# A change to a kernel

A Trainium2 kernel in raw Bass. Each change is traced through the code before it is run; then its result is given, and at the end why.

## The inputs

From the reference program:

~~~python
kernel_name = 'mk_gnn_preln_d2_gnn_r64_6399ad'
_drawn_inputs = setup_inputs
def setup_inputs(seed: int=0):
    np.random.seed(seed)
    _w = jnp.asarray
    def _rec_inputs():
        import jax
        import jax.numpy as jnp
        _gk = jax.random.key(seed)
        x = -0.0008691 + 1 * jax.random.normal(jax.random.fold_in(_gk, 1), (100000, 128), jnp.float32)
        _s = jax.random.randint(jax.random.fold_in(_gk, 2), (12500,), 0, 100000, jnp.int32)
        _d = jax.random.randint(jax.random.fold_in(_gk, 3), (12500,), 0, 100000, jnp.int32)
        _loop = jnp.arange(100000, dtype=jnp.int32)
        src = jnp.concatenate([_s, _d, _loop])
        dst = jnp.concatenate([_d, _s, _loop])
        _o = jnp.argsort(dst, stable=True)
        src = src[_o]
        dst = dst[_o]
        return (x, src, dst)
    x, src, dst = _rec_inputs()
    def _L0_gnn_setup():
        import jax, jax.numpy as jnp
        import numpy as np
        N = 10000
        E = 10000
        D_IN = 128
        D_OUT = 128
        key = jax.random.key(seed)
        k1, k2, k3, k4, k5, k6 = jax.random.split(key, 6)
        x = jax.random.normal(k1, (N, D_IN), dtype=jnp.float32)
        edge_index = jax.random.randint(k2, (2, E), 0, N, dtype=jnp.int64)
        s = 1.0 / np.sqrt(D_IN)
        W_self = jax.random.uniform(k3, (D_OUT, D_IN), jnp.float32, -s, s)
        b_self = jax.random.uniform(k4, (D_OUT,), jnp.float32, -s, s)
        W_neigh = jax.random.uniform(k5, (D_OUT, D_IN), jnp.float32, -s, s)
        b_neigh = jax.random.uniform(k6, (D_OUT,), jnp.float32, -s, s)
        return {'x': x, 'edge_index': edge_index, 'W_self': W_self, 'b_self': b_self, 'W_neigh': W_neigh, 'b_neigh': b_neigh}
    _L0_gnn_all = _L0_gnn_setup()
    _L0_gnn_in = {k: v for k, v in _L0_gnn_all.items() if k in ('W_self', 'b_self', 'W_neigh', 'b_neigh')}
    del _L0_gnn_all
    def _L1_gnn_setup():
        import jax, jax.numpy as jnp
        import numpy as np
        N_NODES = 100000
        N_EDGES = 9375
        D_FEAT = 128
        key = jax.random.key(seed)
        k1, k2 = jax.random.split(key)
        x = jax.random.normal(k1, (N_NODES, D_FEAT), dtype=jnp.float32)
        edge_index = jax.random.randint(k2, (2, N_EDGES), 0, N_NODES, dtype=jnp.int64)
        return {'x': x, 'edge_index': edge_index}
    _L1_gnn_all = _L1_gnn_setup()
    _L1_gnn_in = {k: v for k, v in _L1_gnn_all.items() if k in ()}
    del _L1_gnn_all
    return {'x': x, 'src': src, 'dst': dst, 'L0_gnn_W_self': _L0_gnn_in['W_self'], 'L0_gnn_b_self': _L0_gnn_in['b_self'], 'L0_gnn_W_neigh': _L0_gnn_in['W_neigh'], 'L0_gnn_b_neigh': _L0_gnn_in['b_neigh']}
def setup_inputs(seed=0):
    import zlib
    import numpy as np
    out = dict(_drawn_inputs(seed))
    spreads = {}
    factors = {}
    for name, (base, spread) in spreads.items():
        noise = np.random.default_rng([zlib.crc32(name.encode()), seed]).standard_normal(out[name].shape)
        drawn = base * np.exp(spread * noise) if base else spread * noise
        out[name] = jnp.asarray(drawn.astype(out[name].dtype))
    for name, factor in factors.items():
        out[name] = (out[name] * factor).astype(out[name].dtype)
    return out
~~~

## The kernel

This version passes the check below. Parts that the changes do not touch are left out, as marked.

~~~python
from contextlib import ExitStack
import concourse.bass as bass
from concourse import mybir
f32 = mybir.dt.float32
bf16 = mybir.dt.bfloat16
i32 = mybir.dt.int32
ALU = mybir.AluOpType
ACT = mybir.ActivationFunctionType
AX = mybir.AxisListType
P = 128
D = 128
BT = 8
GT = 4
QUADS = 4
PARTS = 4
# ... lines 16 to 18 left out
XW = 132
# ... lines 20 to 22 left out
HR = (2, 4)
HT = 5
# ... lines 25 to 48 left out
def gnn(nc, x, src, dst, w_self, b_self, w_neigh, b_neigh, samples, pairs, out, loops):
# ... lines 50 to 62 left out
    GROUP_BLOCKS = TP // BT
# ... lines 64 to 71 left out
    COUNTS, SCRATCH, TOTALS = 2 * P, 2 * P + BT, 2 * P + BT + PARTS * GROUP_BLOCKS
# ... lines 73 to 80 left out
        before = len(range(s, NB, RING[0])) if l else 0
# ... lines 82 to 103 left out
        for off in range(-GATHER_AHEAD, RING[l]):
# ... lines 105 to 108 left out
        for off in range(ITERS[l] * RING[l], NB + LAG[0]):
# ... lines 110 to 120 left out
    def tiles(g):
        return [(a, k, 2 * g + a + QUADS * k) for a in range(2) for k in range(2)]
# ... lines 123 to 130 left out
    x1_table = nc.dram_tensor("x1_table", (N, XW), f32, kind="Internal").ap()
    sum_out = nc.dram_tensor("sum_out", (N, XW), f32, kind="Internal").ap()
    sum_in = nc.dram_tensor("sum_in", (N, XW), f32, kind="Internal").ap()
    ctx = ExitStack()
    with ctx:
# ... lines 136 to 143 left out
        quarters = sb("quarters", [P, QUADS], bf16)
# ... lines 145 to 150 left out
        bpart = sb("bpart", [1, 3, GT, D], bf16)
        bias3 = sb("bias3", [P, GT * D], bf16)
# ... lines 153 to 165 left out
        win = sb("win", [TP, TB, 2 * WIN], i32)
        mark = sb("mark", [TP, 3, LOOKED])
        wd = sb("wd", [TP, LOOKED])
        codes = sb("codes", [TP, TB, SLOTS])
        codes4 = sb("codes4", [TP, PARTS, P])
        of_quad = sb("of_quad", [TP, BT])
        of_block = sb("of_block", [TP, GROUP_BLOCKS])
        codeT = sb("codeT", [P, PARTS, GROUP_BLOCKS], i32)
        decoded = sb("decoded", [P, 4, PARTS, GROUP_BLOCKS], i32)
        picked = sb("picked", [P, 3, PARTS, GROUP_BLOCKS])
        joint = sb("joint", [P, 2, GROUP_BLOCKS])
        fillrow = sb("fillrow", [P, DRAWS, NB])
        iota_2 = sb("iota_2", [P, PARTS, P])
        dli = sb("dli", [TP, TB, SLOTS], i32)
        upto = sb("upto", [TP, TB, SLOTS])
        again = sb("again", [TP, TB, SLOTS])
        roots = sb("roots", [TP, TB, SLOTS])
        ones_row = sb("ones_row", [TP, TB * SLOTS])
        work = sb("work", [P, TB * EC])
        SRC = sb("SRC", [P, DRAWS, NB + max(LOT)], i32)
        DL = sb("DL", [P, PARTS, NB])
        DISL = sb("DISL", [P, DRAWS, NB])
        both = sb("both", [P, 2, NB])
        SLOT = ROWS * XW
        X = sb("X", [P, max(RING), SLOT])
        late = X[:, EARLY:max(RING), :].rearrange("p s c -> p (s c)")
        assert 3 * EC + 3 * NT <= (max(RING) - EARLY) * SLOT
        en = late[0:ER, 0:EC].bitcast(i32)
        part = late[0:ER, EC:3 * EC].bitcast(i32).rearrange("p (k c) -> p k c", k=2)
        starts, passed, hot = (late[:, 3 * EC + NT * k:3 * EC + NT * (k + 1)] for k in range(3))
        IDX = sb("IDX", [P, max(RING), DRAWS], i32)
        ST = sb("ST", [P, max(RING), ROWS + 1, 3])
        sd = sb("sd", [P, max(RING), ROWS])
        rstd = sb("rstd", [P, max(RING), ROWS])
        scale = sb("scale", [P, max(RING), ROWS])
        factor = sb("factor", [P, max(RING), ROWS])
        shift = sb("shift", [P, max(RING), ROWS])
        KEPT = (ROWS, DRAWS)
        HW = [HR[l] * KEPT[l] * D for l in range(2)]
        H = [work[:, 0:HW[l]].rearrange("p (a b c) -> p a b c", a=HR[l], b=KEPT[l]) for l in range(2)]
# ... lines 206 to 212 stand in the diff
        aT = area[:, cuts[2]:cuts[3]].rearrange("p (a b c) -> p a b c", a=2, b=2)
        Y = [area[:, 0:HR[l] * BT * (XW, D)[l]].rearrange("p (a b) -> p a b", a=HR[l]) for l in range(2)]
        PADDED = -(-EC // P) * P
        of_edges = area[:, 0:9 * PADDED // 2].bitcast(bf16).rearrange("p (k c) -> p k c", k=9)
        digits = of_edges[:, 0:6, :].rearrange("p (e k) c -> p e k c", e=2)
        facts = of_edges[:, 6:9, :]
        diag = sb("diag", [P, CHECKS, P])
        sums = sb("sums", [P, CHECKS])
        checks = sb("checks", [P, CHECKS, 2])
        rowsum = sb("rowsum", [P, CHECKS])
        rowint = sb("rowint", [P, CHECKS, 2], i32)
        verdict = sb("verdict", [1, 4, CHECKS])
        bad = sb("bad", [1, 1])
        flag = sb("flag", [1, 1], i32)
        rc = sb("rc", [P, HT, BT])
        def own(l, s):
            w = (D, XW)[l]
            return X[:, s, 0:BT * w].rearrange("p (j d) -> p j d", j=BT)
        def got(s):
            return X[:, s, BT * XW:ROWS * XW].rearrange("p (k d) -> p k d", k=DRAWS)
        def row(l, s, r):
            return own(l, s)[:, r, 0:D] if r < BT else got(s)[:, r - BT, 0:D]
        def made(l, y):
            return Y[l][:, y, :].rearrange("p (j d) -> p j d", j=BT)
        g_at = [0]
        def gen(w, dt=f32):
            v = work[:, g_at[0]:g_at[0] + w]
            g_at[0] += w
            assert g_at[0] <= TB * EC
            return v if dt is f32 else v.bitcast(dt)
        g_rows, g_acc, g_msg, g_new, g_own, g_in, g_y = (gen(XW) for _ in range(7))
        g_diag, g_same, g_h, g_hT, g_aT, g_bs, g_bn, g_t1, g_t2 = (gen(P) for _ in range(9))
        g_zero = gen(BT * XW)
        g_keyf, g_sd, g_rs, g_one = (gen(1) for _ in range(4))
        g_idx = gen(2, i32)
        g_st = gen(6)
        g_mv = gen(2)
        g_c = gen(4)
        p_T = ps("p_T", [P, QUADS, 512])
        p_O = [ps(f"p_O{k}", [P, GT * P]) for k in range(4)]
        p_s, p_n = p_O[0:2], p_O[2:4]
        counts = p_T[:, QUADS - 1, COUNTS:COUNTS + BT]
        scratch = p_T[:, QUADS - 1, SCRATCH:TOTALS].rearrange("p (k n) -> p k n", k=PARTS)
        totals = p_T[0:1, QUADS - 1, TOTALS:TOTALS + 2 * CHECKS]
        def out0(off, g):
# ... lines 258 to 264 stand in the diff
        def product(m):
            return p_O[2 + m // 4][:, P * (m % 4):P * (m % 4) + P]
        s_samples = sem("samples_loaded")
        s_edges = sem("edges_loaded")
        s_part = sem("digit_cut")
        s_w = sem("weights_loaded")
        s_const = sem("consts_ready")
        s_dve = sem("dve_order")
        s_hot = sem("sample_rows_marked")
        s_found = sem("sample_rows_found")
        s_ptr = sem("pointers_ready")
        s_win = [sem(f"window_gathered{g}") for g in range(TB)]
        s_wT = sem("weights_transposed")
        s_wcopied = sem("weights_copied")
        s_facts = sem("edge_facts_ready")
        s_digits = sem("digits_ready")
        s_prod = sem("check_products_ready")
        s_prod_read = sem("check_products_read")
        s_codes = sem("codes_spread")
        s_codeT = sem("codes_turned")
        s_coded = sem("codes_copied")
        s_bpart = sem("bias_parts_ready")
        s_bias = sem("bias_placed")
        s_tab = sem("group_tables_ready")
        s_pad = sem("table_end_cleared")
        s_half = sem("half_of_products_done")
        s_sums = sem("row_sums_ready")
        s_total = sem("totals_ready")
        s_total_read = sem("totals_read")
        s_flag = sem("flag_ready")
        s_blank = sem("bias_rows_blank")
        x_loaded = [sem(f"x_loaded{s}") for s in range(max(RING))]
        gathered = [sem(f"gathered{s}") for s in range(max(RING))]
        stored = [[sem(f"stored{l}_{s}") for s in range(HR[l])] for l in range(2)]
        idx_staged = [sem(f"idx_staged{l}") for l in range(2)]
        idx_seen = [sem(f"idx_seen{l}") for l in range(2)]
        st_ready = [sem(f"st_ready{l}") for l in range(2)]
        sd_ready = [sem(f"sd_ready{l}") for l in range(2)]
        inverted = [sem(f"roots_inverted{l}") for l in range(2)]
        factored = sem("link_factors_ready")
# ... lines 305 to 311 left out
        hT_ps = sem("hT_in_psum")
        aT_ps = sem("aT_in_psum")
        hT_sb = sem("hT_in_sbuf")
        aT_sb = sem("aT_in_sbuf")
# ... lines 316 to 319 left out
        prod_ready = [sem(f"products_ready{g}") for g in range(2)]
# ... lines 321 to 334 left out
        def _(sp):
# ... lines 336 to 343 left out
            def load(l, turn, off):
                i, s, _ = place(l, turn, off)
                source, w = ((x, D), (x1_table, XW))[l]
# ... lines 347 to 349 left out
            def store(l, turn, off):
                i, s, _ = place(l, turn, off)
                target, w = ((x1_table, XW), (out, D))[l]
# ... lines 353 to 387 left out
            def general():
# ... lines 389 to 394 left out
                for r, source, sums, target, w in ((2, x, sum_out, x1_table, XW), (4, x1_table, sum_in, out, D)):
                    sp.wait_ge(gs["put"][r - 1], 16 * EC)
                    def tile(n, r0):
                        v = D if r == 2 else XW
# ... lines 399 to 411 left out
        def _(pool):
# ... lines 413 to 494 left out
            def factors(turn, off, n):
# ... lines 496 to 505 left out
                of_own = X[:, s:s + n, 0:BT * XW].rearrange("p n (j d) -> p n j d", j=BT)[:, :, :, D]
                of_got = X[:, s:s + n, BT * XW:ROWS * XW].rearrange("p n (k d) -> p n k d", k=DRAWS)[:, :, :, D]
# ... lines 508 to 522 left out
            def gathers(l, turn, off):
# ... lines 524 to 529 left out
                table, w = ((x, D), (x1_table, XW))[l]
# ... lines 531 to 541 left out
            def general():
                pool.wait_ge(g_zeroed, 16 * 2 * NB)
                for r, table, sums in ((0, x, sum_out), (1, None, sum_in), (3, x1_table, sum_in)):
                    if r == 3:
                        pool.wait_ge(gs["put"][2], 16 * NG)
                    def lot(c):
                        pool.wait_ge(gs["idx"][r], c + 1)
                        pool.sem_inc(idx_seen[0], 1)
                        if table is not None:
                            w = D if r == 0 else XW
# ... lines 552 to 571 left out
        def _(act):
# ... lines 573 to 576 left out
            def take_lot(m):
# ... lines 578 to 582 left out
                else:
                    c = slice(GROUP_BLOCKS * (m - TB), GROUP_BLOCKS * (m - TB) + GROUP_BLOCKS)
                    nc.scalar.copy(DISL[:, :, c], scratch[:, 0:DRAWS, :]).then_inc(s_coded, 1)
            act.wait_ge(s_wT, 2)
            nc.scalar.copy(wsT[:, :], p_O[2][:, 0:D])
            nc.scalar.copy(wnT[:, :], p_O[2][:, D:2 * D]).then_inc(s_wcopied, 1)
            digit(0)
            digit(1)
            take_lot(0)
            for n in range(2, 2 * len(CUTS)):
                digit(n)
            def root0(turn, off):
                i, s, _ = place(0, turn, off)
                act.wait_ge(st_ready[0], i + 1)
                nc.scalar.activation(sd[:, s, :], ST[:, s, 0:ROWS, 2], ACT.Sqrt, bias=eps[:, 0:1], scale=1.0 / D
                                     ).then_inc(sd_ready[0], 1)
            def roots1(turn, off, n):
                i, s, _ = place(1, turn, off)
                act.wait_ge(st_ready[1], i + n)
                nc.scalar.activation(sd[:, s:s + n, :], ST[:, s:s + n, 0:ROWS, 2], ACT.Sqrt, bias=eps[:, 0:1],
                                     scale=1.0 / D).then_inc(sd_ready[1], 1)
            def normalise(l, turn, off, rows):
                i, s, _ = place(l, turn, off)
                y = off % HR[l]
                if rows[0] == 0:
                    act.wait_ge(norm_ready[l], lots(turn, off) if l else i + 1)
                    if not first(i, HR[l]):
                        act.wait_ge((aT_ps, agg_ready)[l], i - HR[l] + 1)
                        if l == 1:
                            act.wait_ge(y_ready, i - HR[1] + 1)
                if l == 1 and first(i, HR[1]) and i == 2:
                    act.wait_ge(s_open, 1)
                for r in rows:
                    if l == 0:
                        o = H[0][:, y, r, :]
                    elif r >= BT:
                        o = H[1][:, y, r - BT, :]
                    else:
                        o = outs1[y][r % 2][:, P * (r // 2):P * (r // 2) + P]
                    last = nc.scalar.activation(o, row(l, s, r), ACT.Relu,
# ... lines 623 to 639 stand in the diff
                if not first(i, HR[0]):
                    act.wait_ge(stored[0][off % HR[0]], stores_before(0, turn, off) * 16)
                nc.scalar.activation(made(0, off % HR[0])[:, :, D], rc[:, off % HT, :], ACT.Sqrt).then_inc(dis_ready, 1)
            def step0(turn, off):
                starting = off < len(START_AHEAD)
                if not starting:
# ... lines 646 to 653 stand in the diff
                    for i in due(off, ROOT_AHEAD):
                        root0(turn, i)
                if there(0, turn, off + 1):
                    normalise(0, turn, off + 1, range(0, MID))
                if off == RUNS_AT + 4:
# ... lines 659 to 666 stand in the diff
                    act.wait_ge(s_total, 1)
                    nc.scalar.copy(verdict[0:1, 0:2, :], totals.rearrange("p (a b) -> p b a", b=2)).then_inc(s_total_read, 1)
                if there(0, turn, off + 1):
                    normalise(0, turn, off + 1, range(MID, ROWS if not own_rows(off + 1) else ROWS - 1))
            def step1(turn, off):
                if there(1, turn, off + 1):
                    normalise(1, turn, off + 1, range(0, MID1))
                if together(turn, off + 2):
                    roots1(turn, off + 2, together(turn, off + 2))
                if there(1, turn, off + 1):
                    normalise(1, turn, off + 1, range(MID1, ROWS - by_pool(off + 1)))
            schedule(0, act, step0)
            def fast():
                schedule(1, act, step1)
            def general():
                for r, n in ((0, EC), (2, NG), (3, EC)):
                    def root_of(c):
                        act.wait_ge(gs["var"][r], c + 1)
                        nc.scalar.activation(g_sd, g_mv[:, 1:2], ACT.Sqrt, bias=eps[:, 0:1]).then_inc(gs["sd"][r], 1)
                        if r == 2:
                            act.wait_ge(gs["diag"][r], c + 1)
                            nc.scalar.activation(g_c[:, 2:3], g_c[:, 1:2], ACT.Sqrt).then_inc(gs["keys"][r], 1)
                    root_of(0)
                    with act.Fori(1, n) as c:
                        root_of(c)
            either(act, fast, general)
        @block.tensor
        def _(pe):
            def turn_lot(m):
                pe.wait_ge(s_codes, m + 1)
                if m > 0:
                    pe.wait_ge(s_coded, m)
                for k in range(PARTS):
                    to = k if m < TB else min(k, DRAWS - 1)
                    last = nc.tensor.matmul(scratch[:, to, :], codes4[:, k, :], of_block[:, :], start=(to == k),
                                            stop=(m < TB or k != DRAWS - 1), skip_group_check=True)
                last.then_inc(s_codeT, 1)
            pe.wait_ge(s_const, 5)
            pe.wait_ge(s_w, 64)
            nc.tensor.transpose(p_O[2][:, 0:D], wraw[:, 0, :], ident[:, :]).then_inc(s_wT, 1)
            nc.tensor.transpose(p_O[2][:, D:2 * D], wraw[:, 1, :], ident[:, :]).then_inc(s_wT, 1)
            pe.wait_ge(s_hot, 1)
            for b in range(TB):
                last = nc.tensor.matmul(found(b), hot[:, TP * b:TP * b + TP], S8f[:, :], start=True, stop=True)
                if b in (LOOKUPS[0][-1], TB - 1):
                    last.then_inc(s_found, 1)
            turn_lot(0)
            pe.wait_ge(s_facts, 2)
            pe.wait_ge(s_digits, 2 * len(CUTS))
            pe.wait_ge(s_wcopied, 1)
            pairs_of = [(facts[:, 0, :], None), (facts[:, 1, :], facts[:, 2, :])]
            pairs_of += [(digits[:, 0, f, :], digits[:, 1, g, :]) for f, g in PRODUCTS]
            for m, (left, right) in enumerate(pairs_of):
                for c in range(0, PADDED, P):
                    other = ones3[:, :] if right is None else right[:, c:c + P]
                    last = nc.tensor.matmul(product(m), left[:, c:c + P], other, start=(c == 0), stop=(c == PADDED - P))
            last.then_inc(s_prod, 1)
            pe.wait_ge(s_bias, 48)
# ... lines 725 to 731 stand in the diff
                    pe.wait_ge(s_total_read, 1)
                for a, k, j in tiles(g):
                    last = nc.tensor.matmul(p_T[:, 2 * g + a, P * k:P * k + P], H[0][:, off % HR[0], j, :], ident[:, :],
                                            start=(k == 0), stop=False, is_transpose=True, skip_group_check=True)
                last.then_inc(hT_ps, 1)
            def aggregate(turn, off):
                i, _, _ = place(0, turn, off)
                p = off % HR[0]
                pe.wait_ge(h_ready[0], 2 * i + 2)
# ... lines 741 to 747 stand in the diff
                        c = slice(P * k, P * k + P) if k < DRAWS - 1 else slice(0, 2 * P)
                        part_of = SEL[0][of, p, k, :] if k < DRAWS - 1 else SEL[0][of, p, k:PARTS, :].rearrange("p a n -> p (a n)")
                        nc.tensor.matmul(p_T[:, q, c], H[0][of, p, BT + k, :], part_of, start=False,
                                         stop=(k == DRAWS - 1), skip_group_check=True)
                if lot_at(off) is not None:
                    turn_lot(lot_at(off))
                if off == SUM_AT:
                    pe.wait_ge(s_sums, 1)
                    nc.tensor.matmul(totals, ones[:, 0:1], checks[:, :, :].rearrange("p a b -> p (a b)"),
                                     start=True, stop=True, skip_group_check=True).then_inc(s_total, 1)
                for k in range(PARTS):
                    c = slice(QUADS * (k % 2), QUADS * (k % 2) + QUADS)
                    nc.tensor.matmul(counts[:, c], SEL_high[:, p, k, :, 1], quarters[:, :], start=(k == 0), stop=False,
                                     skip_group_check=True)
                last = nc.tensor.matmul(counts, ones3[:, :], parts1[:, :], start=False, stop=True,
                                        skip_group_check=True)
                last.then_inc(aT_ps, 1)
            def neighbours(turn, off, g):
                i, _, _ = place(0, turn, off)
                if not first(i, 2):
# ... lines 768 to 774 stand in the diff
                                            start=(c == 0), stop=False, skip_group_check=True)
                last.then_inc(n_ready[g], 1)
            def selves(turn, off, g):
                i, _, _ = place(0, turn, off)
                pe.wait_ge(n_scaled[g], i + 1)
                nc.tensor.matmul(out0(off, g)[:, :], ones3[:, :], bias3[:, :], start=False, stop=False,
                                 skip_group_check=True)
                for j in range(GT):
                    c = slice(P * j, P * j + P)
                    last = nc.tensor.matmul(out0(off, g)[:, c], hT[:, off % HT, g, c], wsT[:, :],
                                            start=False, stop=(j == GT - 1), skip_group_check=True)
                last.then_inc(prod_ready[g], 1)
            def step0(turn, off):
                this, last, before = (there(0, turn, off - k) for k in range(3))
                if this:
                    pe.wait_ge(h_ready[0], 2 * place(0, turn, off)[0] + 1)
                    transpose_h(turn, off, 0)
                    transpose_h(turn, off, 1)
                if last:
                    neighbours(turn, off - 1, 0)
                if before:
                    selves(turn, off - 2, 0)
                if this:
                    aggregate(turn, off)
                if last:
                    neighbours(turn, off - 1, 1)
                if before:
                    selves(turn, off - 2, 1)
            def step1(turn, off):
                i, _, _ = place(1, turn, off)
                this, last = there(1, turn, off), there(1, turn, off - 1)
                if this:
                    if by_pool(off):
                        pe.wait_ge(row_ready, pool_rows(turn, off))
                    pe.wait_ge(h_ready[1], 2 * i + 2)
                    pe.wait_ge(sel_ready[1], i + 1)
                if last:
                    pe.wait_ge(s_half, i)
                ends = [None, None]
                for draw, part_of, col in ((0, 0, 0), (1, 1, 2), (2, 2, 0), (2, 3, 2)):
# ... lines 815 to 829 left out
            def fast():
                pe.wait_ge(s_coded, 2 * TB)
                for q in range(QUADS):
                    last = nc.tensor.matmul(p_T[:, q, :], ones3[:, :], bias3[:, :], start=True, stop=True)
                last.then_inc(s_open, 1)
                schedule(1, pe, step1)
            def general():
# ... lines 837 to 840 left out
                                 start=True, stop=True).then_inc(g_ord, 1)
                for r in (0, 1, 3):
                    def lot(c):
                        pe.wait_ge(gs["diag"][r], c + 1)
                        nc.tensor.matmul(p_T[0:ER, 2, 0:ER], ones[0:ER, 0:ER], g_diag[0:ER, 0:ER],
                                         start=True, stop=True).then_inc(gs["keys"][r], 1)
                        pe.wait_ge(gs["same"][r], c + 1)
                        pe.wait_ge(gs["msg"][r], c + 1)
                        nc.tensor.matmul(p_s[0][0:ER, 0:XW], g_same[0:ER, 0:ER], g_msg[0:ER, :],
                                         start=True, stop=True).then_inc(gs["sum"][r], 1)
                    if r == 0:
                        pe.wait_ge(g_ord, 2)
                    lot(0)
                    with pe.Fori(1, EC) as c:
                        lot(c)
                    if r != 1:
                        continue
                    def tile(n):
                        pe.wait_ge(gs["msg"][2], n + 1)
                        nc.tensor.transpose(p_T[:, 0, 0:P], g_h, ident[:, :])
                        nc.tensor.transpose(p_T[:, 1, 0:P], g_own[:, 0:D], ident[:, :]).then_inc(gs["tT"][2], 1)
                        pe.wait_ge(gs["tS"][2], n + 1)
                        nc.tensor.matmul(p_s[0][:, 0:D], g_hT, wsT[:, :], start=True, stop=True)
                        nc.tensor.matmul(p_s[1][:, 0:D], g_aT, wnT[:, :], start=True, stop=True
                                         ).then_inc(gs["prod"][2], 1)
                    tile(0)
                    with pe.Fori(1, NG) as n:
                        tile(n)
            either(pe, fast, general)
        @block.vector
        def _(dve):
            steps = [0, None]
            V = nc.vector
            def wait_steps(step=None):
                step = steps[0] if step is None else step
                dve.wait_ge(s_dve, step if steps[1] is None else steps[1] + step)
            def counted(ins):
                steps[0] += 1
                ins.then_inc(s_dve, 1)
                return steps[0]
            def done(ins):
                wait_steps(counted(ins))
            V.memset(ones3[:, :], 1.0)
            V.memset(of_edges[:, :, EC:PADDED], 0.0).then_inc(s_facts, 1)
            dve.wait_ge(s_samples, 16)
            V.tensor_copy(S8f[:, 0:PER], S8[:, 0:PER])
            done(V.tensor_copy(next8[:, :], S8[:, PER:PER + 1]))
            dve.wait_ge(s_const, 3)
            done(V.tensor_scalar(passed, starts, S8f[:, 0:1], None, ALU.is_gt))
            V.scalar_tensor_tensor(hot, starts, next8[:, 0:1], passed, ALU.is_le, ALU.mult).then_inc(s_hot, 1)
            V.tensor_scalar(end[:, :], start[:, :], float(P), None, ALU.add)
            V.memset(eps[:, :], EPS)
            V.memset(bias3[:, :], 0.0).then_inc(s_blank, 1)
            def point(n):
                c = slice(LOOKUPS[n][0], LOOKUPS[n][-1] + 1)
                dve.wait_ge(s_found, n + 1)
                for b in LOOKUPS[n]:
                    last = V.tensor_scalar(seen[:, :], found(b)[:, 0:PER], start[:, b:b + 1], None, ALU.is_lt, ALU.add,
                                           accum_out=cnt_in[:, b:b + 1])
                    if b != LOOKUPS[n][-1]:
                        done(last)
                done(last)
                for b in LOOKUPS[n]:
                    last = V.scalar_tensor_tensor(ptr_f[:, b:b + 1], cnt_in[:, b:b + 1], -1.0, found(b)[:, PER:PER + 1],
                                                  ALU.add, ALU.add)
                done(last)
                done(V.tensor_scalar(ptr_f[:, c], ptr_f[:, c], 0.0, LAST_SAMPLE, ALU.max, ALU.min))
                V.tensor_scalar(ptr_i[:, c], ptr_f[:, c], float(2 * SAMPLE), None, ALU.mult).then_inc(s_ptr, 1)
            def cut_digit(n):
                e, k = divmod(n, len(CUTS))
                if n >= 2:
                    dve.wait_ge(s_digits, n - 1)
                V.tensor_scalar(part[:, n % 2, :], (es, ed)[e][:, :], CUTS[k], 63, ALU.arith_shift_right,
                                ALU.bitwise_and).then_inc(s_part, 1)
            def compare_edges():
                V.tensor_tensor(facts[:, 0, 0:EC], ed[:, :], en[:, :], ALU.is_gt)
                V.tensor_tensor(facts[:, 1, 0:EC], ed[:, :], en[:, :], ALU.not_equal)
                V.tensor_tensor(facts[:, 2, 0:EC], ed[:, :], es[:, :], ALU.is_equal).then_inc(s_facts, 1)
            def marks(b, half=None):
                w = win[:, b, :].rearrange("p (n k) -> p n k", k=2)
                if half != 1:
                    dve.wait_ge(s_win[b], 16)
                    V.tensor_tensor(mark[:, 0, :], w[:, 0:LOOKED, 0], w[:, 0:LOOKED, 1], ALU.is_equal)
                    done(V.tensor_tensor(mark[:, 1, :], w[:, 0:LOOKED, 0], w[:, 1:LOOKED + 1, 0], ALU.not_equal))
                if half != 0:
                    done(V.tensor_tensor(mark[:, 2, :], mark[:, 0, :], mark[:, 1, :], ALU.mult))
# ... lines 927 to 937 left out
            def spread(m, values):
                if m > 0:
                    dve.wait_ge(s_codeT, m)
                for k in range(PARTS):
                    of = (slice(0, HALF), slice(0, HALF), slice(HALF, SLOTS), slice(SLOTS - 1, HALF - 1, -1))[k]
                    c = slice(QUADS * (k % 2), QUADS * (k % 2) + QUADS)
                    last = V.scalar_tensor_tensor(
                        codes4[:, k, :].rearrange("p (q n) -> p q n", q=QUADS),
                        values[:, of].rearrange("p (a n) -> p a n", a=1).to_broadcast([TP, QUADS, HALF]), 0.0,
                        of_quad[:, c].rearrange("p (q a) -> p q a", a=1).to_broadcast([TP, QUADS, HALF]), ALU.max, ALU.mult)
# ... lines 948 to 973 left out
            def split_bias():
                dve.wait_ge(s_w, 64)
                done(V.tensor_tensor(bsum[0:1, 0, :], brow[0:1, 0, :], brow[0:1, 1, :], ALU.add))
                for k in range(3):
                    a, b = bsum[0:1, k % 2, :], bsum[0:1, (k + 1) % 2, :]
                    V.tensor_copy(bpart[0:1, k, :, :], a.rearrange("p (j d) -> p j d", j=1).to_broadcast([1, GT, D])
# ... lines 980 to 1036 left out
            def beside(k):
                for g, at in BEGIN.items():
                    r = k - at
                    if r in (0, 1):
                        marks(g, r)
                    if r == 2:
                        code_links(g)
                    if 3 <= r < 11:
                        draw(g, r - 3)
                    if r == 10:
                        spread(g, codes[:, g, :])
                    if r in (12, 13, 14):
                        decode(g, r - 12)
                if k == -4:
                    marks(1)
                if k == -3:
                    code_links(1)
                    draw(1, 0)
                if -2 <= k <= 0:
                    draw(1, 2 * k + 5)
                    draw(1, 2 * k + 6)
                if k == 1:
                    draw(1, 7)
                    spread(1, codes[:, 1, :])
                if k == 3:
                    decode(1)
                if k == -1:
                    read_products()
                if k == 4:
                    add_products()
                if k == 0:
                    for s in range(HR[0]):
                        V.memset(made(0, s)[:, :, D:XW], 0.0)
                if k == COUNT_AT:
                    count_full()
                if k == COUNT_AT + 1:
                    cut_sums()
                if k == SUM_AT + 2:
                    read_totals()
                    judge()
                if k >= RUNS_AT:
# ... lines 1078 to 1084 stand in the diff
            V.tensor_reduce(of_quad[:, :], ident[0:TP, 0:TP].rearrange("p (n j) -> p j n", j=BT), AX.X, ALU.add)
            done(V.tensor_reduce(of_block[:, :], ident[0:TP, 0:TP].rearrange("p (n j) -> p n j", j=BT), AX.X, ALU.add))
            dve.wait_ge(s_edges, 48)
            cut_digit(0)
            cut_digit(1)
            marks(0)
            code_links(0)
            for r in range(SLOTS // 8):
                draw(0, r)
            spread(0, codes[:, 0, :])
            cut_digit(2)
            dve.wait_ge(s_const, 6)
            decode(0)
            V.memset(SRC[:, :, NB:], 0).then_inc(s_pad, 1)
            for n in range(3, 2 * len(CUTS)):
                cut_digit(n)
            compare_edges()
            V.memset(parts1[:, :], 1.0 / P)
            V.memset(ones[:, :], 1.0)
            V.memset(ones_row[:, :], 1.0)
            V.memset(rowsum[:, :], 0.0)
            V.memset(verdict[0:1, 3, :], 0.0)
            done(V.memset(verdict[0:1, 2, :], 0.0))
            V.memset(verdict[0:1, 2, 1:2], float(loops))
            done(V.memset(quarters[:, :], 0.0))
            for q in range(QUADS):
                last = V.memset(quarters[HALF * q:HALF * q + HALF, q:q + 1], 1.0)
            done(last)
            split_bias()
            def stats(l, turn, off):
                i, s, uses = place(l, turn, off)
                if l == 1:
                    uses = uses + len(range(s, NB, RING[0]))
                dve.wait_ge(x_loaded[s], uses * 16)
                for r in range(0, ROWS, 2):
                    if r == BT:
                        dve.wait_ge(gathered[s], landed(l, s, turn, off))
                    if r + 1 < ROWS:
                        two = own(l, s)[:, r:r + 2, 0:D] if r < BT else got(s)[:, r - BT:r - BT + 2, 0:D]
                        of = two.rearrange("p r c -> p c r")
# ... lines 1125 to 1135 left out
                V.reciprocal(rstd[:, s:s + n, 0:ROWS], sd[:, s:s + n, 0:ROWS]).then_inc(inverted[1], 1)
            def select(l, turn, off):
                i, s, _ = place(l, turn, off)
                if not first(i, HR[l]):
                    dve.wait_ge((aT_ps, agg_ready)[l], i - HR[l] + 1)
                if l == 0:
                    dve.wait_ge(s_tab, group_of(i) + 1)
                V.tensor_tensor(SEL[l][:, off % HR[l], :, :],
                                iota_2[:, :, :], DL[:, :, bass.ds(i, 1)].to_broadcast([P, PARTS, P]),
                                ALU.is_equal).then_inc(sel_ready[l], 1)
            def scales1(turn, off, n):
                i, s, _ = place(1, turn, off)
                dve.wait_ge(factored, lots(turn, off))
                dve.wait_ge(inverted[1], lots(turn, off))
                V.tensor_tensor(scale[:, s:s + n, 0:ROWS], rstd[:, s:s + n, 0:ROWS], factor[:, s:s + n, 0:ROWS], ALU.mult
                                ).then_inc(scale_made, 1)
            def shifts0(turn, off):
                i, s, _ = place(0, turn, off)
                dve.wait_ge(inverted[0], i + 1)
                V.scalar_tensor_tensor(shift[:, s, :], ST[:, s, 0:ROWS, 1], -1.0, scale[:, s, :], ALU.mult, ALU.mult
                                       ).then_inc(norm_ready[0], 1)
            def shifts1(turn, off, n):
                i, s, _ = place(1, turn, off)
                dve.wait_ge(scale_made, lots(turn, off))
                V.scalar_tensor_tensor(shift[:, s:s + n, 0:ROWS], ST[:, s:s + n, 0:ROWS, 1], -1.0,
                                       scale[:, s:s + n, 0:ROWS], ALU.mult, ALU.mult).then_inc(norm_ready[1], 1)
            def scaled(turn, off, g):
                i, _, _ = place(0, turn, off)
                dve.wait_ge(counts_read, i + 1)
                dve.wait_ge(n_ready[g], i + 1)
                bank = out0(off, g)[:, :].rearrange("p (a k b) -> p a k b", a=2, k=2)
                by = of_half(rc[:, off % HT, :].rearrange("p (a b) -> p a b", b=1).to_broadcast([P, BT, P]), g)
                V.tensor_tensor(bank, bank, by, ALU.mult).then_inc(n_scaled[g], 1)
            def added(turn, off, g):
                i, s, _ = place(0, turn, off)
                y = off % HR[0]
                if g == 0 and not first(i, HR[0]):
                    dve.wait_ge(stored[0][y], stores_before(0, turn, off) * 16)
                dve.wait_ge(prod_ready[g], i + 1)
                V.tensor_tensor(of_half(made(0, y)[:, :, 0:D], g), out0(off, g)[:, :].rearrange("p (a k b) -> p a k b", a=2, k=2),
# ... lines 1176 to 1182 stand in the diff
            def finish1(turn, off, g):
                i, s, _ = place(1, turn, off)
                y = off % HR[1]
                if g == 0:
                    if first(i, HR[1]):
                        for k in range(HR[0]):
                            dve.wait_ge(stored[0][k], 16 * len(range(k, NB, HR[0])))
                    else:
                        dve.wait_ge(stored[1][y], stores_before(1, turn, off) * 16)
                    dve.wait_ge(agg_ready, i + 1)
                last = V.scalar_tensor_tensor(made(1, y)[:, g:BT:2, :], outs1[y][g][:, :].rearrange("p (a b) -> p a b", a=GT),
                                              0.0, own(1, s)[:, g:BT:2, 0:D], ALU.max, ALU.add)
                if g == 1:
                    last.then_inc(y_ready, 1)
            def step0(turn, off):
                this, last, before = (there(0, turn, off - k) for k in range(1, 4))
                if last:
                    scaled(turn, off - 2, 1)
                if before:
                    added(turn, off - 3, 0)
                if this:
                    inverse_counts(turn, off - 1)
                starting = off < len(START_AHEAD)
                if not starting:
                    beside(off)
                for i in due(off, STATS_AHEAD):
                    stats(0, turn, i)
                if before:
                    added(turn, off - 3, 1)
                if starting:
                    for i in due(off, ROOT_AHEAD):
                        inverse0(turn, i)
                for i in due(off, SHIFT_AHEAD):
                    shifts0(turn, i)
                if this:
                    scaled(turn, off - 1, 0)
                if there(0, turn, off + 1):
                    select(0, turn, off + 1)
                if starting:
                    beside(off)
# ... lines 1223 to 1243 left out
            def general():
# ... lines 1245 to 1271 left out
                def lot(r, c):
# ... lines 1273 to 1280 left out
                    V.tensor_scalar(g_same[0:ER, 0:ER], p_T[0:ER, 2, 0:ER], g_keyf[0:ER, :], None, ALU.is_equal
# ... lines 1282 to 1289 left out
                    V.tensor_tensor(g_new[0:ER, :], p_s[0][0:ER, 0:XW], g_acc[0:ER, :], ALU.add
                                    ).then_inc(gs["new"][r], 1)
                    dve.wait_ge(gs["put"][r], 16 * c + 16)
                def tile(r, n):
# ... lines 1294 to 1304 left out
                    V.tensor_copy(g_hT, p_T[:, 0, 0:P])
                    V.tensor_copy(g_aT, p_T[:, 1, 0:P]).then_inc(gs["tS"][r], 1)
# ... lines 1307 to 1349 left out
    both = _np.zeros((reach, 2), dst.dtype)
# ... lines 1351 to 1362 left out
~~~

## The check

Each version is built for the chip and then run in the instruction-level simulator with its race detector on. The run must end, and the outputs must be finite and agree with the reference within bounds. A version can fail by a data race, a semaphore race, a deadlock, NaN or inf, wrong values, a read of memory that it has not written, or a refusal by the build. The simulator fills memory that was never written with NaN and refuses most reads of bytes that still belong to an earlier tile. The race detector takes semaphore waits and drains, with what follows from them, as order. Queue order serves between TensorE's matmuls and transposes, except in the row-tile case below; on another engine it does not order a compute instruction's write after an earlier compute instruction's read, whatever the distance. It also counts as data races, when nothing orders them, two engines on one PSUM bank and 32-partition quadrant, reads included; two matmuls from different row tiles of one tiling mode into one bank and quadrant; and two Pool instructions in which different Q7 cores both read or both write the same 16 partitions, the cores being counted from each operand's start partition. A wait on an engine's compute instruction covers its earlier compute instructions. Most reads of SBUF or PSUM bytes last written under another tensor's name are refused, padding included.

## Change 1, to the kernel above

~~~diff
--- before.py
+++ after.py
@@ -206,7 +206,7 @@
         SW = [HR[l] * PARTS * P for l in range(2)]
         SEL = [work[:, HW[l]:HW[l] + SW[l]].rearrange("p (a b c) -> p a b c", a=HR[l], b=PARTS) for l in range(2)]
         SEL_high = work[:, HW[0]:HW[0] + SW[0]].bitcast(bf16).rearrange("p (a b c h) -> p a b c h", a=HR[0], b=PARTS, h=2)
-        sizes = (HR[0] * BT * XW, HT * 2 * GT * P, 2 * 2 * (GT * P + 2 * BT))
+        sizes = (HR[0] * BT * XW, HT * 2 * GT * P, 2 * 2 * 2 * (2 * P + BT))
         area = sb("area", [P, max(sum(sizes), 9 * (EC + P) // 2)])
         cuts = [sum(sizes[:k]) for k in range(4)]
         hT = area[:, cuts[1]:cuts[2]].rearrange("p (a b c) -> p a b c", a=HT, b=2)
@@ -258,7 +258,7 @@
             return p_O[2 * (off % 2) + g]
         outs1 = ((p_O[0], p_O[1]), (p_O[2], p_O[3]), (p_T[:, 0, :], p_T[:, 1, :]), (p_T[:, 2, :], p_T[:, 3, :]))
         def summed(off, g):
-            return aT[:, off % 2, g, 0:GT * P + 2 * BT * g].rearrange("p (a c) -> p a c", a=2)
+            return aT[:, off % 2, g, :].rearrange("p (a c) -> p a c", a=2)
         def found(b):
             bank, at = (p_T[:, 0, :], b) if b in LOOKUPS[0] else (p_O[(b - 2) // 4], (b - 2) % 4)
             return bank[0:TP, (PER + 1) * at:(PER + 1) * (at + 1)]
@@ -623,17 +623,18 @@
                                                 bias=shift[:, s, r:r + 1], scale=scale[:, s, r:r + 1])
                     if r == BT - 1 or r == rows[-1] and r > BT:
                         last.then_inc(h_ready[l], 1)
-            def spill_h(turn, off, g):
+            def spill_h(turn, off):
                 i, _, _ = place(0, turn, off)
-                act.wait_ge(hT_ps, 2 * i + g + 1)
+                act.wait_ge(hT_ps, 2 * i + 2)
                 if not first(i, HT):
-                    act.wait_ge(prod_ready[g], i - HT + 1)
-                nc.scalar.copy(hT[:, off % HT, g, :].rearrange("p (a c) -> p a c", a=2), p_T[:, 2 * g:2 * g + 2, 0:2 * P]
+                    act.wait_ge(prod_ready[1], i - HT + 1)
+                nc.scalar.copy(hT[:, off % HT, :, :].rearrange("p g (a c) -> p (g a) c", a=2), p_T[:, :, 0:2 * P]
                                ).then_inc(hT_sb, 1)
-            def spill_a(turn, off, g):
+            def spill_a(turn, off):
                 i, _, _ = place(0, turn, off)
                 act.wait_ge(aT_ps, i + 1)
-                nc.scalar.copy(summed(off, g), p_T[:, 2 * g:2 * g + 2, 0:2 * P + BT * g]).then_inc(aT_sb, 1)
+                nc.scalar.copy(aT[:, off % 2, :, :].rearrange("p g (a c) -> p (g a) c", a=2), p_T[:, :, 0:2 * P + BT]
+                               ).then_inc(aT_sb, 1)
             def dis(turn, off):
                 i, _, _ = place(0, turn, off)
                 act.wait_ge(counts_read, i + 1)
@@ -646,8 +647,7 @@
                     for i in due(off, ROOT_AHEAD):
                         root0(turn, i)
                 if there(0, turn, off):
-                    spill_h(turn, off, 0)
-                    spill_h(turn, off, 1)
+                    spill_h(turn, off)
                 if there(0, turn, off - 3):
                     dis(turn, off - 3)
                 if starting:
@@ -659,8 +659,7 @@
                     act.wait_ge(s_runs, 1)
                     nc.scalar.activation(roots[:, :, :], upto[:, :, :], ACT.Sqrt, bias=ones[0:TP, 0:1]).then_inc(s_roots, 1)
                 if there(0, turn, off):
-                    spill_a(turn, off, 0)
-                    spill_a(turn, off, 1)
+                    spill_a(turn, off)
                 if lot_at(off) is not None:
                     take_lot(lot_at(off))
                 if off == SUM_AT:
@@ -725,7 +724,7 @@
             def transpose_h(turn, off, g):
                 i, _, _ = place(0, turn, off)
                 if not first(i, 1):
-                    pe.wait_ge(aT_sb, 2 * i + g - 1)
+                    pe.wait_ge(aT_sb, i)
                 if g == 1 and lot_at(off - 1) is not None:
                     pe.wait_ge(s_coded, lot_at(off - 1) + 1)
                 if g == 1 and off - 1 == SUM_AT:
@@ -741,7 +740,7 @@
                 if own_rows(i):
                     pe.wait_ge(row_ready, own_rows(i))
                 pe.wait_ge(sel_ready[0], i + 1)
-                pe.wait_ge(hT_sb, 2 * i + 2)
+                pe.wait_ge(hT_sb, i + 1)
                 for k in range(DRAWS):
                     for q in range(QUADS):
                         of = slice(HALF * q, HALF * q + HALF)
@@ -768,7 +767,7 @@
                     pe.wait_ge(prod_used[g], i - 1)
                 if off == 1 and g == 0:
                     pe.wait_ge(s_prod_read, 1)
-                pe.wait_ge(aT_sb, 2 * i + g + 1)
+                pe.wait_ge(aT_sb, i + 1)
                 for a, k, _ in tiles(g):
                     c = 2 * a + k
                     last = nc.tensor.matmul(out0(off, g)[:, P * c:P * c + P], summed(off, g)[:, a, P * k:P * k + P], wnT[:, :],
@@ -1078,7 +1077,7 @@
                     links_of(k - RUNS_AT)
                 if DIS_AT <= k < DIS_AT + TB:
                     spread(TB + k - DIS_AT, roots[:, k - DIS_AT, :])
-            V.memset(p_T[:, QUADS - 2, COUNTS:SCRATCH], 0.0)
+            V.memset(p_T[:, 0:QUADS - 1, COUNTS:SCRATCH], 0.0)
             point(0)
             point(1)
             dve.wait_ge(s_const, 5)
@@ -1176,7 +1175,7 @@
                                 of_half(own(0, s), g), ALU.add).then_inc(prod_used[g], 1)
             def inverse_counts(turn, off):
                 i, _, _ = place(0, turn, off)
-                dve.wait_ge(aT_sb, 2 * i + 2)
+                dve.wait_ge(aT_sb, i + 1)
                 if not first(i, HT):
                     dve.wait_ge(dis_ready, i - HT + 1)
                 V.reciprocal(rc[:, off % HT, :], summed(off, 1)[:, 1, 2 * P:2 * P + BT]).then_inc(counts_read, 1)
~~~

### Trace

1. The hunks, in order.
- `sizes[2]` goes from 2·2·(512+16) = 2112 to 2·2·2·(256+8) = 2112 words of `area`.
- `summed` takes all 528 columns of `aT[:, off % 2, g, :]` for both g.
- `spill_h` becomes one ScalarE copy of four `p_T` banks, with waits `hT_ps >= 2i+2` and `prod_ready[1] >= i-HT+1`, and one `hT_sb` increment.
- `spill_a` becomes one copy of `p_T[:, :, 0:264]`, with one `aT_sb` increment.
- Two hunks of ScalarE `step0` call each spill once.
- `transpose_h` waits `aT_sb >= i`.
- `aggregate` waits `hT_sb >= i+1`.
- `neighbours` waits `aT_sb >= i+1`.
- The VectorE memset of columns `COUNTS:SCRATCH` (256:264) covers banks 0 to 2 instead of bank 2 alone.
- `inverse_counts` waits `aT_sb >= i+1`.

2. Space and layout. The size is unchanged, so `cuts` and `aT` stay where they were, at [P, 2, 2, 528]. The destination `"p g (a c) -> p (g a) c"` gives c = 264, a g step of 528 = 2·264, so (g a) merges into four rows matching the source [P, 4, 264]. For `hT`, a g step of 512 and c = 256 merge likewise. In `summed(off, g)[:, a, P*k:P*k+P]`, a now steps 264 for both g, which is what the spill writes. `summed(off, 1)[:, 1, 256:264]` is row 3, the bank that holds `counts`. The source spans four PSUM banks through a later dimension; the Trainium skill, "Advanced Engine Details and Errata", states that trn2 can read several banks in one instruction.

3. `hT_sb`. ScalarE increments it once per block. After blocks 0, 1 and i it holds 1, 2 and i+1, and `aggregate` waits for exactly those values. `hT_ps` still gains 2 per block, and the wait of 2i+2 covers both halves of the transposes. Is the `hT` slot `off % 5` free? The wait `prod_ready[1] >= i-4` names `selves(i-5, 1)`. TensorE issues `selves(off-2, 0)` before `selves(off-2, 1)` in the same step, and a wait on an engine's compute instruction covers its earlier compute instructions, so the dropped wait on `prod_ready[0]` is implied.

4. `aT_sb`. It holds i+1 after `spill_a(i)`. `transpose_h(i, g)` waits for i, which is the end of the spill of block i-1 from all four banks: for i = 1 the value 1, for the last block NB-1. `neighbours(i, g)` and `inverse_counts(i)` wait for i+1, their own block. No value can be met by a different increment, since one ScalarE instruction per block raises it.

5. Reuse of the `aT` slot. `spill_a(i)` overwrites slot i % 2, last read by `neighbours(i-2, g)` and `inverse_counts(i-2)`. The neighbours are issued in TensorE step i-1, before `aggregate(i)`, and `act.wait_ge(aT_ps, i + 1)` covers them. For the VectorE read, `scaled(i-2, 0)` waits `counts_read >= i-1`, `selves(i-2, 0)` waits `n_scaled[0] >= i-1` and stands before `aggregate(i)` in step i. That chain orders the reciprocal before the spill.

6. Deadlock. TensorE step i runs transposes, `neighbours(i-1, 0)`, `selves(i-2, 0)`, then `aggregate(i)`, which needs `spill_h(i)`. That spill's own waits name only the transposes of step i and `selves(i-5, 1)`. `spill_a(i)` needs `aggregate(i)`, and the transposes of i+1 need `spill_a(i)`. Each wait names an earlier event, so no cycle forms.

7. Steady-state bank conflicts. The merged `spill_a(i)` reads banks 0 to 3 after `aT_ps >= i+1`, and TensorE next writes `p_T` only after `aT_sb >= i+1`. `take_lot` and the read of `totals` are on ScalarE too, and the waits on `s_coded` and `s_total_read` before `transpose_h(.., 1)` remain.

8. New bytes read. `spill_a` now reads columns 256:264 of banks 0 and 1, which it did not read before. Their only printed writer is the widened memset, under the name `p_T`. Is it ordered before `spill_a(0)`? Later VectorE instructions such as `select(0)` increment `sel_ready[0]`, `aggregate(0)` waits on it, and `aT_ps` follows. The read is of written bytes. The `start=True` matmuls clear written-bits, not data, so the zeros persist.

9. The memset itself, against TensorE. The VectorE order at the start is:
- `scalar_tensor_tensor(hot, ...).then_inc(s_hot, 1)`;
- `tensor_scalar(end, ...)`, `memset(eps)`, `memset(bias3).then_inc(s_blank, 1)`;
- `V.memset(p_T[:, 0:QUADS - 1, COUNTS:SCRATCH], 0.0)`, with no wait before it and no increment on it;
- `point(0)`, which begins with `dve.wait_ge(s_found, 1)`.

TensorE runs `pe.wait_ge(s_hot, 1)` and then `matmul(found(b), ...)` for b in `range(TB)`. `found` returns `p_T[:, 0, :]` for b in `LOOKUPS[0]`, sliced to partitions `0:TP`. `LOOKUPS[0][-1]` is indexed, so the list is not empty, and at least one matmul writes bank 0 of `p_T`, quadrant 0 included.

10. Does anything order those two? From VectorE to TensorE, the only wait between the weight transposes and the `found` matmuls is `s_hot`, which is raised four instructions before the memset, so it does not cover it. The other waits there, `s_const >= 5` and `s_w >= 64`, come before; no printed VectorE line increments either, and VectorE itself waits on both. From TensorE to VectorE, `s_found >= 1` is waited only after the memset is issued. The memset writes all 128 partitions of bank 0. Columns 256:264 may be disjoint from `(PER + 1) * at`, but the Trainium skill, "PSUM — Partial Sum Buffer", states that two engines on one bank and quadrant collide even at disjoint columns, and the check counts this as a data race. The old memset touched bank 2 only, which no `found` matmul uses; the other lookups go to `p_O`. The new memset and the first `found` matmul are therefore unordered on bank 0.

11. Remaining places. Bank 1 is first written by `transpose_h(0, 0)`, after `h_ready[0]`, which descends from `shifts0` on VectorE, later than the memset. `turn_lot(0)` writes bank 3, which the memset leaves alone. Layer 1 and the general path are untouched in the diff; their left-out lines are not traced.

12. Weighing. Counts, shapes, slot reuse and first reads all close. The one fault is the pair in step 10: a VectorE write and a TensorE write to `p_T` bank 0 with no semaphore path in either direction. It lies in the prologue, before any changed loop code runs, and it is a missing order on every schedule. The remaining doubt is only whether the detector flags it when the two do not overlap in simulated time, and it works from waits, not timing. The forecast is a data race by PSUM bank conflict.

Verdict before the run: it fails with a data race (chance of passing: 8 in 100).

### Result

The version failed with a data race.

~~~text
PsumBankConflict: PSUM bank conflict (core 0): PE WRITE(p_T) and the earlier DVE WRITE(p_T) both use PSUM bank 0, partitions 0-31, and nothing orders them: the earlier instruction is DVE instruction #10 and engine PE is only synchronized with DVE instructions through #6.
Prior Instruction I-12981 : DVE Memset out=[dt.float32@p_T_set+256:[[2048, 128], [512, 3], [1, 8]]] mode=Const constant=0 
Current Instruction I-6639 :  PE Matmult wait:S[sample_rows_marked]>=1 out=[dt.float32@p_T_set:[[2048, 112], [1, 124]]] in=[dt.float32@S8f_set:[[124, 128], [1, 124]], dt.float32@X_set+13211:[[14520, 128], [1, 112]]] start_tensor_calc=True stop_tensor_calc=True tile_size=(128, 128) tile_position=(0, 0) 
~~~

## Trying a fix

Steps 9 and 10 found it: DVE #10 is the widened memset, and the first `found` matmul, held only by `sample_rows_marked`, is ordered with DVE through #6. The clear must precede the `s_hot` increment, which reuses that wait and needs no new semaphore.

~~~diff
--- before.py
+++ after.py
@@ -887,4 +887,5 @@
             dve.wait_ge(s_const, 3)
             done(V.tensor_scalar(passed, starts, S8f[:, 0:1], None, ALU.is_gt))
+            V.memset(p_T[:, 0:QUADS - 1, COUNTS:SCRATCH], 0.0)
             V.scalar_tensor_tensor(hot, starts, next8[:, 0:1], passed, ALU.is_le, ALU.mult).then_inc(s_hot, 1)
             V.tensor_scalar(end[:, :], start[:, :], float(P), None, ALU.add)
@@ -1078,5 +1079,4 @@
                 if DIS_AT <= k < DIS_AT + TB:
                     spread(TB + k - DIS_AT, roots[:, k - DIS_AT, :])
-            V.memset(p_T[:, 0:QUADS - 1, COUNTS:SCRATCH], 0.0)
             point(0)
             point(1)
~~~

The wait on `s_hot` now covers the memset, so every `found` matmul follows it, and the earlier weight transposes write `p_O[2]`, not `p_T`. A start flag clears bits, not data, so the zeros stay readable by `spill_a`. No semaphore count or space total moves. The remaining risk is a fault in the merged spills that the prologue race hid; their waits close on the printed lines, so a pass is likely. Chance of passing: 88 in 100.

The patched version passed the check.

The pass confirms that the memset is now ordered before the lookups and that no second fault shows; the patched version was not run on a chip. It cures the fault and keeps the merged spills. It gives up any overlap of the memset with the lookups. "The clear must precede the `s_hot` increment" is too strong: a place behind `point(1)`, after both `s_found` waits, would order the pair too. The try's "close on the printed lines" is also too strong: `place`, `first` and `schedule`, which set the block numbers and the order of the steps, stand in left-out lines.

## Why change 1 failed

The deciding rule stands in the check and in the Trainium skill, "PSUM — Partial Sum Buffer": two engines need an order on one bank and quadrant, disjoint columns included. Before the change the memset wrote bank `QUADS - 2` = 2, which no `found` matmul uses.

A chip would be harmed if the two overlapped (not run): the same page reports a collision error, status 1004, with the VectorE write mostly dropped.

The trace in hindsight. The forecast of a data race was right. Steps 9 and 10 decided it and hold: they counted `s_hot` as raised four instructions before the memset. Step 8's "only printed writer" is too wide: `fast()` also prints a matmul into all of `p_T[:, q, :]`, columns 256:264 included, but that belongs to layer 1 and does not touch the order that step 8 argues for. For `s_const` and `s_w`, step 10 rested on printed lines only; the message shows that neither wait orders the matmul after DVE #10. Step 11's link from `h_ready[0]` to `shifts0` leaned on `norm_ready`, whose first trips depend on left-out scheduling lines. The result settles the doubt in step 12: the pair is flagged from the waits. The patched version keeps the merged spills and passes, which supports the conclusions of steps 2 to 7 in the simulator.

To carry over. When a PSUM memset or copy is widened to more banks, list every other engine's use of each newly covered bank and 32-partition quadrant, prologue matmuls included. Check that waits or drains, directly or through a chain, put each of those uses after the widened instruction or before it; disjoint columns do not protect it.
